# A change to a kernel

A Trainium2 kernel in raw Bass. Each change is traced through the code before it is run; then its result is given, and at the end why.

## The inputs

From the reference program:

~~~python
kernel_name = 'mk_early_fusion_embed_d1_tok_img256_r4_d23538'
~~~

The reference program's inputs, by name, type and shape:

~~~text
x: float32 [64, 1, 128, 128]
x_txt: int32 [64, 32]
L0_tok_W: float32 [7, 64]
L0_tok_b: float32 [64]
L0_txt_leaf_ids: int32 [2048, 8]
L0_txt_op_ids: int32 [2048, 7]
L0_txt_comp_emb: float32 [256, 64]
L0_txt_op_emb: float32 [64, 64]
L0_txt_W_bin: float32 [192, 64]
L0_txt_b_bin: float32 [64]
L0_txt_gamma: float32 [64]
L0_txt_beta: float32 [64]
L0_attn_Wqkv: float32 [3, 64, 192]
L0_attn_Wproj: float32 [64, 64]
L0_attn_bproj: float32 [64]
L0_ffn_gamma: float32 [64]
L0_ffn_beta: float32 [64]
L0_ffn_Wr: float32 [64, 8]
L0_ffn_br: float32 [8]
L0_ffn_W1: float32 [8, 64, 128]
L0_ffn_b1: float32 [8, 128]
L0_ffn_W2: float32 [8, 128, 64]
L0_ffn_b2: float32 [8, 64]
~~~

## The kernel

This version passes the check below. Parts that the changes do not touch are left out, as marked.

~~~python
from contextlib import ExitStack
import numpy as np
import concourse.bass as bass
from concourse import mybir
F32 = mybir.dt.float32
F32R = mybir.dt.float32r
BF16 = mybir.dt.bfloat16
I32 = mybir.dt.int32
U32 = mybir.dt.uint32
ALU = mybir.AluOpType
ACT = mybir.ActivationFunctionType
AX = mybir.AxisListType
P = 128
B = 64
D = 64
NTOK = 96
T = NTOK // 2
TXT_T = 16
CH = 4
NCH = T // CH
HALO = 3
DIL = (1, 2, 3)
ND = 3
KW = 3
EPS = 1e-5
EPS2 = EPS * EPS
IMG = 128
NG = 4
G8 = 8 * NG
NLEAF = 8
NOP = 7
NID = 16
SP = 16
TXT = 2048
VB = 512
NE = 8
HID = 128
NHT = 4
NEG = -1e30
def ap_of(view, dims):
    return bass.AP(tensor=view.tensor, offset=view.offset, ap=[list(view.ap[0]), *dims])
class Count:
    def __init__(self, sem):
        self.sem, self.base, self.n = sem, 0, 0
    def add(self, ins):
        ins.then_inc(self.sem, 1)
        self.n += 1
        return self.base + self.n
    def value(self):
        return self.base + self.n
    def enter(self, turns, per):
        self.outer, self.per, self.start = (self.base, self.n), per, self.base + self.n
        self.base, self.n = turns * per + self.start, 0
    def leave(self, turns):
        assert self.n == self.per, (self.n, self.per)
        self.base, self.n = self.start + turns * self.per, 0
def build(nc, x):
    ctx = ExitStack()
    with ctx:
        def sb(name, shape, dt=F32):
            return ctx.enter_context(nc.sbuf_tensor(name, shape, dt))
        def sem(name):
            return ctx.enter_context(nc.semaphore(name))
        PS = ctx.enter_context(nc.psum_tensor("PS", [P, 8, 512], F32))
        ident = sb("ident", [P, P])
        identb = sb("identb", [P, P], BF16)
        gt = sb("gt", [P, G8])
# ... lines 68 to 71 left out
        REG = (T + 2 * HALO) * 2 * ND * D
# ... lines 73 to 80 left out
        def late(*shape):
            n = int(np.prod(shape))
            v = imgf[:, taken[0]:taken[0] + n]
            taken[0] += n
            names = "abc"[:len(shape)]
            return v.rearrange(f"p ({' '.join(names)}) -> p {' '.join(names)}", **dict(zip(names, shape)))
# ... lines 87 to 136 left out
        r1 = sb("r1", [P, CH])
        prod = late(CH * ND * KW * D)
        lg = sb("lg", [P, CH, ND * KW])
        ex = sb("ex", [P, CH, ND * KW])
        at = sb("at", [P, CH, ND * KW])
        mx = sb("mx", [P, CH * ND])
        sm = sb("sm", [P, CH * ND])
# ... lines 144 to 164 left out
        b2p = sb("b2p", [96, NE * D], BF16)
        rl = sb("rl", [P, CH, NE])
        v8 = sb("v8", [P, CH, NE])
        i8 = sb("i8", [P, CH, NE], U32)
# ... lines 169 to 231 left out
        uv_done = sem("uv_done")
        uv_saved = sem("uv_saved")
# ... lines 234 to 238 left out
        at_ready = sem("at_ready")
        ap_ready = sem("ap_ready")
        apl_ready = sem("apl_ready")
        av_done = sem("av_done")
        sm_ready = sem("sm_ready")
# ... lines 244 to 247 left out
        z2tp_done = sem("z2tp_done")
        z2T_ready = sem("z2T_ready")
        lg_done = sem("lg_done")
        lg_used = sem("lg_used")
# ... lines 252 to 265 left out
        def apart(eng, s, value, addressed=False):
            if not isinstance(value, int):
                value = eng.snap(eng.to_reg(value))
            for _ in range(1 + addressed):
                eng.wait_ge(zeroed, 1)
            eng.wait_ge(s, value)
        def has(k, first, last):
            return not isinstance(k, int) or first <= k <= last
        def upto(k, n):
            return min(k + n, NCH) if isinstance(k, int) else k + n
        def window(n, buf, t0, i, first):
            d = DIL[i]
            return ap_of(buf[:, bass.ds(t0 + HALO - d, 1), first:first + 1], [[n, CH], [d * n, KW], [1, D]])
        def products(i):
            return ap_of(prod[:, CH * KW * D * i:CH * KW * D * i + 1], [[KW * D, CH], [D, KW], [1, D]])
        def logit_products(eng, k, i):
            u = ap_of(uv[:, bass.ds(k * CH + HALO, 1), D * i:D * i + 1], [[2 * ND * D, CH], [0, KW], [1, D]])
            return eng.tensor_tensor(products(i), u, window(D, zall, k * CH, i, 0), ALU.mult)
        def value_products(eng, k, i):
            a = ap_of(at[:, 0:1, KW * i:KW * i + 1], [[ND * KW, CH], [1, KW], [0, D]])
            return eng.tensor_tensor(products(i), a, window(2 * ND * D, uv, k * CH, i, D * (ND + i)), ALU.mult)
        LOOP = (3, NCH - 3)
        def turns(eng, turn, count=None):
            for k in range(LOOP[0]):
                before = count.value() if count else 0
                turn(k)
            if count:
                per = count.value() - before
                count.enter(0, per)
                first = count.start
            with eng.Fori(*LOOP) as k:
                if count:
                    count.base = (k - LOOP[0]) * per + first
                turn(k)
            if count:
                count.leave(LOOP[1] - LOOP[0])
            for k in range(LOOP[1], NCH + 2):
                turn(k)
        LOG = 2 * ND * D
        def chunk_of(n):
            if isinstance(n, int):
                return NCH - 1 if n == 0 else n - 1
            return n - 1
        @block.sync
        def _(sp):
            sp.dma_start(tok[:, :], x["tok"]).then_inc(ld_tok, 16)
            sp.dma_start(ident[:, :], x["ident"]).then_inc(ld_const, 16)
            sp.dma_start(gt[:, :], x["gt"]).then_inc(ld_const, 16)
            sp.dma_start(iota3[:, :], x["iota3"]).then_inc(ld_const, 16)
            sp.dma_start(iota8[:, :], x["iota8"]).then_inc(ld_const, 16)
            for i in range(4):
                sp.dma_start(img[:, 16 * i:16 * i + 16, :], x["img"][:, 16 * i:16 * i + 16, :])\
                  .then_inc(ld_img[i], 16)
            sp.dma_start(w1[0:D, :], x["w1"]).then_inc(ld_ffn, 16)
            sp.dma_start(w1[D:P, :], x["w1"]).then_inc(ld_ffn, 16)
            sp.dma_start(w2[:, :, :], x["w2"]).then_inc(ld_ffn, 16)
            for h in range(2):
                sp.dma_start(wr[D * h:D * h + D, :], x["wr"]).then_inc(ld_ffn, 16)
                sp.dma_start(fgc[D * h:D * h + D, :], col("fg")).then_inc(ld_ffn, 16)
                sp.dma_start(fbc[D * h:D * h + D, :], col("fb")).then_inc(ld_ffn, 16)
            sp.dma_start(brow[:, :], x["br"].rearrange("(a n) -> a n", a=1)).then_inc(ld_ffn, 16)
            sp.dma_start(b1[:, :], x["b1"]).then_inc(ld_ffn, 16)
            sp.wait_ge(zeroed, 2)
            for q in range(3):
                sp.dma_start(b2x[32 * q:32 * q + 1, :], x["b2"].rearrange("(a n) -> a n", a=1))\
                  .then_inc(ld_b2, 16)
            o = x["out"].rearrange("b (h t) d -> h b t d", h=2)
            def store(k):
                sp.wait_ge(out_ready, k + 1)
                for h in range(2):
                    sp.dma_start(o[h, :, bass.ds(k * CH, CH), :],
                                 hall[D * h:D * h + D, bass.ds(k * CH, CH), :]).then_inc(stored, 16)
            with sp.Fori(0, NCH) as k:
                store(k)
            sp.wait_ge(stored, 16 * 2 * NCH)
        @block.gpsimd
        def _(pool):
# ... lines 343 to 353 left out
            def root(out, var, scale, add, n, done):
                t = n_pw.add(pool.tensor_scalar(out, var, scale, add, ALU.mult, ALU.add))
                pool.wait_ge(pw, t)
                pool.tensor_tensor(out, out, nh[:, 0:n], ALU.pow).then_inc(done, 1)
# ... lines 358 to 363 left out
            LV = ((0, 8), (8, 4), (12, 2))
            def text(g, lv):
                a, n = LV[lv]
                apart(pool, ss_done[lv], g - lv + 1)
                root(rt[:, a:a + n], ss[:, a:a + n], 1.0 / D, EPS, n, rt_done[lv])
# ... lines 369 to 387 left out
            def norm1(n):
                apart(pool, var1, n + 1)
                root(r1[:, :], mm1[:, :, 1], 1.0, EPS, CH, rstd1)
            def bias(n):
                c = chunk_of(n)
                pool.wait_ge(zs_ready, n + 1)
                v = hall[:, bass.ds(c * CH, CH), :]
                pool.tensor_tensor(v, v, bproj[:, :].unsqueeze(1).to_broadcast([P, CH, D]), ALU.add)\
                    .then_inc(hb_ready, 1)
            def weighted(k):
                pool.wait_ge(wf_ready, k + 1)
                if not (isinstance(k, int) and k == 0):
                    pool.wait_ge(out_ready, k)
                for q in range(NE // 2):
# ... lines 402 to 404 left out
                    split = lambda v: v.rearrange("p (t e d) -> p t e d", t=CH, e=2)
                    i = pool.tensor_tensor(split(ysum[:, :] if q == 0 else y), split(y), w, ALU.mult)
                    if q > 0:
                        pool.wait_ge(pw, n_pw.add(i))
# ... lines 409 to 413 left out
            def turn(k):
                if has(k, 0, NCH - 1):
                    if has(k, 1, NCH):
                        pool.wait_ge(av_done, k)
                    pool.wait_ge(uv_saved, upto(k, 2) * CH)
                    apart(pool, zs_ready, upto(k, 3), True)
                    logit_products(pool, k, ND - 1).then_inc(sp_ready, 1)
                if has(k, 2, NCH + 1):
                    weighted(k - 2)
                if has(k, 0, NCH - 4):
                    norm1(k + 3)
                if has(k, 0, NCH - 1):
                    pool.wait_ge(uv_saved, upto(k, 3) * CH)
                    apart(pool, at_ready, k + 1, True)
                    value_products(pool, k, ND - 1).then_inc(apl_ready, 1)
                if has(k, 0, NCH - 1):
                    apart(pool, var2, k + 1)
                    root(r2[:, :], mm2[:, :, 1], 1.0 + EPS, EPS2, CH, rstd2)
                if has(k, 0, NCH - 4):
                    bias(k + 3)
            pool.wait_ge(ld_att, ATT_LOADS * 16)
# ... lines 435 to 441 left out
        def _(act):
# ... lines 443 to 460 left out
            def save_o1(q):
                act.wait_ge(o1_done, q + 1)
                act.copy(o1[:, :, 16 * q:16 * q + 16].rearrange("p g b -> p b g"),
                         PS[:, q, :].rearrange("p (b g) -> p b g", b=16)).then_inc(o1_saved, 1)
# ... lines 465 to 474 left out
            for i in range(6):
                act.wait_ge(emb_done, i + 1)
                parts = P if i < 2 else D
                act.copy(hall[0:parts, 8 * i:8 * i + 8, :],
                         PS[0:parts, i, :].rearrange("p (j d) -> p j d", d=D)).then_inc(emb_saved, 1)
# ... lines 480 to 483 left out
            def spread(v):
                for r in range(NLEAF + NOP):
                    s = r % 3
                    act.wait_ge(bc_done, v * 15 + r + 1)
                    if not (isinstance(v, int) and r < 3):
                        act.wait_ge(bc_used, v * 15 + r - 2)
                    act.copy(bcb[:, s, :], PS[:, s, :]).then_inc(bc_saved, 1)
# ... lines 491 to 493 left out
            def square(g, lv):
                a, n = ((0, 8), (8, 4), (12, 2))[lv]
                act.wait_ge(x_done[lv], g - lv + 1)
                if not (isinstance(g, int) and g - lv < 1):
                    act.wait_ge(ss_done[lv], g - lv)
                if lv == 0:
                    if not (isinstance(g, int) and g == 0):
                        act.wait_ge(z_done[0], g)
                    act.copy(x1s[:, :, :], PS[:, 4, :].rearrange("p (n d) -> p n d", d=D)).then_inc(x1_saved, 1)
                    act.wait_ge(x1_saved, g + 1)
                src = x1s[:, :, :].rearrange("p n d -> p (n d)") if lv == 0 else \
                    (PS[:, 5, 0:256] if lv == 1 else PS[:, 6, 0:128])
                act.activation(sq[:, a:a + n, :], src.rearrange("p (n d) -> p n d", d=D), ACT.Square)\
                    .then_inc(sq_done[lv], 1)
            def save_zt(g, lv):
                act.wait_ge(zt_done[lv], g - lv)
                if lv == 0:
                    act.copy(z1T[:, :, :], PS[:, 0, :].rearrange("p (n q) -> p n q", n=4)).then_inc(zt_saved[0], 1)
                else:
                    act.copy(z2T_[:, :, :], PS[:, 1, 0:256].rearrange("p (n q) -> p n q", n=2)).then_inc(zt_saved[1], 1)
            def text(g, do):
                if "x0" in do:
                    square(g, 0)
                if "t1" in do:
                    save_zt(g, 0)
                if "t2" in do:
                    save_zt(g, 1)
                for lv in (1, 2):
                    if f"x{lv}" in do:
                        square(g, lv)
            text(0, TEXT_STEPS[0])
            text(1, TEXT_STEPS[1])
            with act.Fori(2, 8) as g:
                text(g, TEXT_ALL)
            text(8, TEXT_STEPS[8])
            text(9, TEXT_STEPS[9])
            def save_zT(n):
                act.wait_ge(ztp_done, n + 1)
                if not (isinstance(n, int) and n == 0):
                    act.wait_ge(uv_done, n * CH)
                act.copy(zT[:, :, :], PS[:, 0, :].rearrange("p (t n) -> p t n", t=CH)).then_inc(zT_ready, 1)
            def save_uv(n, some):
                for t in some:
                    act.wait_ge(uv_done, n * CH + t + 1)
                    act.copy(uv[:, bass.ds(chunk_of(n) * CH + HALO + t, 1), :],
                             PS[:, (1, 7)[t % 2], 0:2 * ND * D].unsqueeze(1)).then_inc(uv_saved, 1)
            def norm1(n):
                save_zT(n)
                save_uv(n, range(CH))
            def gelu(k, e):
                act.wait_ge(h_done, k * NE + e + 1)
                if not (isinstance(k, int) and k == 0 and e < NHT):
                    act.wait_ge(y2_done, k * NE + e - NHT + 1)
                act.activation(hT[:, e % NHT, :, :], PS[:, 2 + e % 2, :].rearrange("p (t n) -> p t n", t=CH),
                               ACT.Gelu, bias=b1[:, e:e + 1]).then_inc(h_saved, 1)
            def save_y(k, q):
                act.wait_ge(y2_done, k * NE + 2 * q + 2)
                if not (isinstance(k, int) and k == 0):
                    act.wait_ge(y_used, (k - 1) * (NE // 2) + q + 1)
                act.copy(ybuf[:, q, :], PS[:, 4 + q % 2, :]).then_inc(y_saved, 1)
            def turn(k):
                now, ex_, n1 = has(k, 0, NCH - 1), has(k, 1, NCH), has(k, 0, NCH - 4)
                if ex_:
                    for e in range(3):
                        gelu(k - 1, e)
                if now:
                    act.wait_ge(sm_ready, k + 1)
                    act.activation(ex[:, :, :], lg[:, :, :], ACT.Tanh, scale=0.5).then_inc(ex_ready, 1)
                if ex_:
                    gelu(k - 1, 3)
                    save_y(k - 1, 0)
                    act.wait_ge(dm_ready, k)
                    act.activation(th[:, :], dm[:, :], ACT.Tanh, scale=0.5).then_inc(th_ready, 1)
                    gelu(k - 1, 4)
                    save_y(k - 1, 1)
                    gelu(k - 1, 5)
                if n1:
                    save_zT(k + 3)
                    save_uv(k + 3, (0, 1))
                if ex_:
                    gelu(k - 1, 6)
                    save_y(k - 1, 2)
                if n1:
                    save_uv(k + 3, (2, 3))
                if ex_:
                    gelu(k - 1, 7)
                if now:
                    act.wait_ge(z2tp_done, k + 1)
                    act.copy(z2T[:, :, :], PS[:, 0, :].rearrange("p (t n) -> p t n", t=CH)).then_inc(z2T_ready, 1)
                if ex_:
                    save_y(k - 1, 3)
            norm1(0)
            v0 = ND * D
            act.wait_ge(uv_saved, CH)
            act.copy(uv[D:P, 0:HALO, v0:], uv[0:D, T:T + HALO, v0:])
            norm1(1)
            act.wait_ge(uv_saved, 2 * CH)
            act.copy(uv[0:D, T + HALO:, v0:], uv[D:P, HALO:2 * HALO, v0:]).then_inc(halo_v, 1)
            norm1(2)
            act.wait_ge(ffn_ready, 1)
            turns(act, turn)
        @block.tensor
        def _(pe):
            def mm(out, lhsT, rhs, start, stop):
                return pe.matmul(out, lhsT, rhs, start=start, stop=stop, skip_group_check=True)
            def rows_transformed(q):
                pe.wait_ge(ld_img[q], 16)
                for b in range(16):
                    i = mm(PS[:, q, G8 * b:G8 * b + G8], img[:, 16 * q + b, :], gt[:, :], True, True)
                i.then_inc(o1_done, 1)
            pe.wait_ge(ld_const, 64)
            pe.wait_ge(consts, 1)
            for q in range(3):
                rows_transformed(q)
            pe.wait_ge(zc_ready, 1)
            for c in range(2):
                i = pe.transpose(PS[0:D, 6, P * c:P * c + P], zc[:, c, :], ident[:, :])
            i.then_inc(zct_done, 1)
            pe.wait_ge(wc_ready, 1)
            pe.wait_ge(zct_saved, 1)
            pe.wait_ge(ld_txt, TXT_LOADS * 16)
            for c in range(2):
                mm(PS[:, 5, P * c:P * c + D], zcT[:, c, :], wg[0:D, 0, :], True, True)
                mm(PS[:, 5, P * c + D:P * c + P], zcT[:, c, :], wg[0:D, 2, :], True, True)
            for h in range(2):
                o = PS[D * h:D * h + D, 5, 4 * D:5 * D]
                mm(o, opT[:, :], wall[0:D, 1, :], True, False)
                mm(o, tbc[:, :].to_broadcast([P, D]), wall[:, 0, :], False, False)
                i = mm(o, ones[:, 0:D], wall[0:1, 3, :], False, True)
            i.then_inc(tab_done, 1)
            pe.wait_ge(ld_att, ATT_LOADS * 16)
            for i in range(ND):
                for h in range(2):
                    o = PS[D * h:D * h + D, 7, :]
                    mm(o[:, D * i:D * i + D], wqkvT[:, i, 0, :], wqkvT[:, i, 1, :], True, True)
                    last = mm(o[:, D * (ND + i):D * (ND + i) + D], wqkvT[:, i, 2, :], wproj[:, :], True, True)
            last.then_inc(mv_done, 1)
            rows_transformed(3)
            pe.wait_ge(o1_saved, 4)
            pe.wait_ge(tab_ready, 1)
            for g in range(NG):
                for r in range(8):
                    half, i8_ = (0, r) if r < 6 else (1, r - 6)
                    c = (i8_ % 4) * P + g * G8
                    i = mm(PS[D * half:D * half + D, 4 + i8_ // 4, c:c + G8], o1[:, 8 * g + r, :], gt[:, :], True, True)
            i.then_inc(y_done, 1)
            pe.wait_ge(ya_ready, 1)
            pe.wait_ge(mv_ready, 1)
            for i in range(6):
                n = P if i < 2 else D
                q = i // 4
                c = (i % 4) * P
                last = pe.transpose(PS[0:D, 6 + q, c:c + n],
                                    ya[0:n, 8 * i:8 * i + 8, :].rearrange("p j m -> p (j m)"), ident[0:n, 0:n])
                if i in (3, 5):
                    last.then_inc(yt_done, 1)
            pe.wait_ge(ld_emb, 128)
            for i in range(6):
                if i % 4 == 0:
                    pe.wait_ge(yt_saved, (2, 3)[i // 4])
                n = P if i < 2 else D
                mm(PS[0:n, i, :], yt[:, i, 0:n], wbd[:, :, :].rearrange("p j d -> p (j d)"), True, True)\
                    .then_inc(emb_done, 1)
            pe.wait_ge(ld_ffn, FFN_LOADS * 16)
            for e in range(NE):
                mm(PS[:, 7, e:e + 1], w1[0:D, HID * e:HID * e + HID], fbc[0:D, :], True, True)
            mm(PS[:, 7, NE:2 * NE], fbc[0:D, :].to_broadcast([D, P]), wr[0:D, :], True, False)
            mm(PS[:, 7, NE:2 * NE], ones[:, :], brow[:, :], False, True).then_inc(bias_done, 1)
            pe.wait_ge(idb_ready, 1)
            pe.wait_ge(emb_saved, 6)
# ... lines 664 to 670 left out
            def spread(v):
                for r in range(NLEAF + NOP):
                    if not (isinstance(v, int) and r < 3):
                        apart(pe, bc_saved, v * 15 + r - 2, True)
                    mm(PS[:, r % 3, :], identb[0:NID, r:r + 1].to_broadcast([NID, P]),
                       idsT[:, bass.ds(v * VB, VB)], True, True).then_inc(bc_done, 1)
            spread(0)
            with pe.Fori(1, 4) as v:
                spread(v)
            def text(g, do):
                if "x0" in do:
                    if not (isinstance(g, int) and g == 0):
                        pe.wait_ge(x1_saved, g)
                    for s in range(2):
                        at_ = lambda r: r[:, bass.ds((g * 2 + s) * P, P)]
                        for k in range(4):
                            o = PS[:, 4, D * (4 * s + k):D * (4 * s + k) + D]
                            first = True
                            for side in range(2):
                                for c in range(2):
                                    for part in range(3):
                                        mm(o, at_(onehot[:, 2 * (2 * k + side) + c, :]),
                                           tab[:, part, P * c + D * side:P * c + D * side + D], first, False)
                                        first = False
                            for part in range(2):
                                i = mm(o, at_(onehot_op[:, k, :]), opab[:, part, :], False, part == 1)
                    i.then_inc(x_done[0], 1)
                if "t1" in do:
                    pe.wait_ge(z_done[0], g)
                    for n in range(4):
                        i = pe.transpose(PS[:, 0, P * n:P * n + P],
                                         z1[:, 2 * n:2 * n + 2, :].rearrange("p n d -> p (n d)"), ident[:, :])
                    i.then_inc(zt_done[0], 1)
                if "t2" in do:
                    pe.wait_ge(z_done[1], g - 1)
                    for n in range(2):
                        i = pe.transpose(PS[:, 1, P * n:P * n + P],
                                         z2[:, 2 * n:2 * n + 2, :].rearrange("p n d -> p (n d)"), ident[:, :])
                    i.then_inc(zt_done[1], 1)
                if "x1" in do:
                    pe.wait_ge(zt_saved[0], g)
                    for s in range(2):
                        for k in range(2):
                            n = 2 * s + k
                            o = PS[:, 5, D * n:D * n + D]
                            mm(o, z1T[:, n, :], wg[:, 0, :], True, False)
                            for part in range(2):
                                i = mm(o, onehot_op[:, 4 + k, bass.ds((g * 2 - 2 + s) * P, P)],
                                       opab[:, part, :], False, part == 1)
                    i.then_inc(x_done[1], 1)
                if "x2" in do:
                    pe.wait_ge(zt_saved[1], g - 1)
                    if not (isinstance(g, int) and g == 2):
                        pe.wait_ge(z_done[2], g - 2)
                    for s in range(2):
                        o = PS[:, 6, D * s:D * s + D]
                        mm(o, z2T_[:, s, :], wg[:, 0, :], True, False)
                        for part in range(2):
                            i = mm(o, onehot_op[:, 6, bass.ds((g * 2 - 4 + s) * P, P)], opab[:, part, :], False, part == 1)
                    i.then_inc(x_done[2], 1)
            pe.wait_ge(bc_used, 60)
            text(0, TEXT_STEPS[0])
            text(1, TEXT_STEPS[1])
            with pe.Fori(2, 8) as g:
                text(g, TEXT_ALL)
            text(8, TEXT_STEPS[8])
            text(9, TEXT_STEPS[9])
            def transpose1(n):
                pe.wait_ge(zs_ready, n + 1)
                if not (isinstance(n, int) and n < 4):
                    pe.wait_ge(z2T_ready, n - 3)
                for t in range(CH):
                    i = pe.transpose(PS[:, 0, P * t:P * t + P], zs[:, t, :, :].rearrange("p a d -> p (a d)"), ident[:, :])
                i.then_inc(ztp_done, 1)
            def project(n, some):
                pe.wait_ge(zT_ready, n + 1)
                for t in some:
                    if not (isinstance(n, int) and n == 0 and t < 2):
                        pe.wait_ge(uv_saved, n * CH + t - 1)
                    o = PS[:, (1, 7)[t % 2], 0:2 * ND * D]
                    mm(o, zT[:, t, :], mvh[:, :], True, False)
                    mm(o, zT[:, t, :], mvl[:, :], False, True).then_inc(uv_done, 1)
            def transpose2(k):
                pe.wait_ge(z2s_ready, k + 1)
                for t in range(CH):
                    i = pe.transpose(PS[:, 0, P * t:P * t + P], z2s[:, t, :, :].rearrange("p a d -> p (a d)"), ident[:, :])
                i.then_inc(z2tp_done, 1)
            def logits(k):
                pe.wait_ge(z2T_ready, k + 1)
                if not (isinstance(k, int) and k == 0):
                    pe.wait_ge(lg_used, k)
                for t in range(CH):
                    o = PS[:, 1, LOG + NE * t:LOG + NE * t + NE]
                    mm(o, z2T[:, t, :], wrh[:, :], True, False)
                    i = mm(o, z2T[:, t, :], wrl[:, :], False, True)
                i.then_inc(lg_done, 1)
            def hidden(k, e):
                o = PS[:, 2 + e % 2, :]
                z = z2T[:, :, :].rearrange("p t n -> p (t n)")
                if e < 2 and not (isinstance(k, int) and k == 0):
                    pe.wait_ge(h_saved, k * NE + e - 1)
                mm(o, w1h[:, HID * e:HID * e + HID], z, True, False)
                mm(o, w1l[:, HID * e:HID * e + HID], z, False, True).then_inc(h_done, 1)
            def expert(k, e):
                q = e // 2
                pe.wait_ge(h_saved, k * NE + e + 1)
                if e + 2 < NE:
                    hidden(k, e + 2)
                if e % 2 == 0:
                    if not (isinstance(k, int) and k == 0 and q < 2):
                        pe.wait_ge(y_saved, k * (NE // 2) + q - 1)
                    mm(PS[:, 4 + q % 2, :], onesb[:, :],
                       b2p[:, 2 * D * q:2 * D * q + 2 * D].unsqueeze(1).to_broadcast([96, CH, 2 * D]), True, False)
                for t in range(CH):
                    c = (2 * t + e % 2) * D
                    i = mm(PS[:, 4 + q % 2, c:c + D], hT[:, e % NHT, t, :], w2[:, e, :], False, e % 2 == 1)
                i.then_inc(y2_done, 1)
            def add_values(k):
                o = PS[:, 6, 0:CH * D].rearrange("p (t d) -> p t d", d=D)
                for i in (1, 2):
                    pe.wait_ge((ap_ready, apl_ready)[i - 1], k + 1)
                    for j in range(KW):
                        v = products(i).rearrange("p t k d -> p k t d")[:, j, :, :]
                        last = mm(o, ident[:, :], v, i == 1 and j == 0, i == ND - 1 and j == KW - 1)
                last.then_inc(av_done, 1)
            def turn(k):
                now, ex_, n1 = has(k, 0, NCH - 1), has(k, 1, NCH), has(k, 0, NCH - 4)
                if ex_:
                    logits(k - 1)
                    hidden(k - 1, 0)
                    hidden(k - 1, 1)
                    for e in range(5):
                        expert(k - 1, e)
                if now:
                    add_values(k)
                if n1:
                    transpose1(k + 3)
                    project(k + 3, (0, 1))
                if ex_:
                    for e in range(5, 7):
                        expert(k - 1, e)
                if n1:
                    project(k + 3, (2, 3))
                if now:
                    transpose2(k)
                if ex_:
                    expert(k - 1, 7)
            pe.wait_ge(mv_ready, 1)
            for n in range(3):
                transpose1(n)
                project(n, range(CH))
            pe.wait_ge(ffn_ready, 1)
            turns(pe, turn)
        @block.vector
        def _(dve):
            own = Count(vec)
            def after(t, bare=False, addressed=False):
                (apart(dve, vec, t, addressed) if bare else dve.wait_ge(vec, t))
            dve.memset(wall[:, :, :], 0.0).then_inc(zeroed, 1)
            dve.memset(b2x[:, :], 0.0).then_inc(zeroed, 1)
            dve.memset(wbd[:, :, :], 0.0).then_inc(zeroed, 1)
            dve.memset(ones[:, :], 1.0)
            dve.memset(onesb[:, :], 1.0)
            own.add(dve.memset(opab[D:P, 1, :], 0.0))
            own.add(dve.memset(b2p[:, :], 0.0))
            own.add(dve.memset(ya[:, :, 7:8], 1.0))
            own.add(dve.memset(zall[0:D, 0:HALO, :], 0.0))
            own.add(dve.memset(zall[D:P, T + HALO:, :], 0.0))
            dve.wait_ge(ld_const, 64)
            dve.tensor_copy(identb[:, :], ident[:, :]).then_inc(consts, 1)
            dve.wait_ge(ld_txt, TXT_LOADS * 16)
            for c in range(2):
                t = own.add(dve.bn_stats(stc[:, c, :], comp[:, c, :]))
            after(t)
            for c in range(2):
                i = dve.bn_aggr(mvc[:, c, :], stc[:, c, :])
            i.then_inc(vc_ready, 1)
            t = own.add(dve.tensor_reduce(wsum[:, :], wall[:, :, :], AX.X, ALU.add))
            after(t)
            t = own.add(dve.tensor_scalar(wsum[:, :], wsum[:, :], 1.0 / D, None, ALU.mult))
# ... lines 851 to 889 left out
            y = PS[:, 4:6, :].rearrange("p a n -> p (a n)")
            for n, half in ((6, 0), (2, 1)):
                p0 = D * half
                for g2 in range(2):
                    dst = bass.AP(tensor=ya[:, :, :].tensor, offset=ya[p0:p0 + D, 0:1, 2 * g2:2 * g2 + 1].offset,
# ... lines 895 to 925 left out
            def spread(v):
                for r in range(NLEAF + NOP):
                    s = r % 3
                    dve.wait_ge(bc_saved, v * 15 + r + 1)
                    if r < NLEAF:
                        for c in range(2):
                            i = dve.tensor_scalar(onehot[:, 2 * r + c, bass.ds(v * VB, VB)], bcb[:, s, :],
                                                  iota3[:, c:c + 1], None, ALU.is_equal)
                    else:
                        i = dve.tensor_scalar(onehot_op[:, r - NLEAF, bass.ds(v * VB, VB)], bcb[:, s, :],
                                              iota3[:, 2:3], None, ALU.is_equal)
                    i.then_inc(bc_used, 1)
# ... lines 938 to 941 left out
            LV = ((0, 8, 4), (8, 4, 5), (12, 2, 6))
            def sums(g, lv):
                a, n, _ = LV[lv]
                dve.wait_ge(sq_done[lv], g - lv + 1)
                dve.tensor_reduce(ss[:, a:a + n], sq[:, a:a + n, :], AX.X, ALU.add).then_inc(ss_done[lv], 1)
            def scaled(g, lv):
                a, n, bank = LV[lv]
                dve.wait_ge(rt_done[lv], g - lv + 1)
                src = x1s[:, :, :] if lv == 0 else PS[:, bank, 0:n * D].rearrange("p (n d) -> p n d", d=D)
                if lv < 2:
                    z = z1 if lv == 0 else z2
                    if not (isinstance(g, int) and g - lv < 1):
                        dve.wait_ge(zt_done[lv], g - lv)
                    dve.tensor_tensor(z[:, :, :], src, rt[:, a:a + n].unsqueeze(2).to_broadcast([P, n, D]), ALU.mult)\
# ... lines 956 to 968 left out
            def text(g, do):
                for lv in range(3):
                    if f"x{lv}" in do:
                        sums(g, lv)
                for lv in range(3):
                    if f"x{lv}" in do:
                        scaled(g, lv)
# ... lines 976 to 985 left out
            def tiles(c):
                return bass.ds(c * CH, CH)
            def stats1(n):
                c = chunk_of(n)
                for t_ in range(CH):
                    t = own.add(dve.bn_stats(st1[:, t_, :], hall[:, bass.ds(c * CH + t_, 1), :].squeeze(1)))
                after(t, True)
                for t_ in range(CH):
                    i = dve.bn_aggr(mm1[:, t_, :], st1[:, t_, :])
                i.then_inc(var1, 1)
            def z1_(n):
                c = chunk_of(n)
                dve.wait_ge(rstd1, n + 1)
                if not (isinstance(n, int) and n == 0):
                    dve.wait_ge(ztp_done, n)
                for t_ in range(CH):
# ... lines 1002 to 1005 left out
                z = zall[:, bass.ds(c * CH + HALO, CH), :]
                t = own.add(dve.tensor_copy(zs[:, :, 0, :].bitcast(F32R), z))
                after(t)
                dve.tensor_tensor(zs[:, :, 1, :], z, zs[:, :, 0, :], ALU.subtract).then_inc(zs_ready, 1)
            def scores(k):
                dve.wait_ge(uv_saved, upto(k, 2) * CH)
                for i in range(ND):
                    if i < ND - 1:
                        after(own.add(logit_products(dve, k, i)))
                    else:
                        dve.wait_ge(sp_ready, k + 1)
                    t = own.add(dve.tensor_reduce(lg[:, :, KW * i:KW * i + KW], products(i), AX.X, ALU.add))
                after(t)
                l3 = lg[:, :, :].rearrange("p t (i k) -> p (t i) k", k=KW)
                t = own.add(dve.tensor_reduce(mx[:, :], l3, AX.X, ALU.max))
                after(t)
                dve.tensor_tensor(l3, l3, mx[:, :].unsqueeze(2).to_broadcast([P, CH * ND, KW]), ALU.subtract)\
                    .then_inc(sm_ready, 1)
            def attend(k):
                dve.wait_ge(ex_ready, k + 1)
                e3 = ex[:, :, :].rearrange("p t (i k) -> p (t i) k", k=KW)
                a3 = at[:, :, :].rearrange("p t (i k) -> p (t i) k", k=KW)
                t = own.add(dve.tensor_scalar(at[:, :, :], ex[:, :, :], -1.0, 1.0, ALU.mult, ALU.add))
                after(t)
                t = own.add(dve.reciprocal(at[:, :, :], at[:, :, :]))
                after(t)
                t = own.add(dve.scalar_tensor_tensor(ex[:, :, :], ex[:, :, :], 1.0, at[:, :, :], ALU.add, ALU.mult))
                after(t)
                t = own.add(dve.tensor_reduce(sm[:, :], e3, AX.X, ALU.add))
                after(t)
                t = own.add(dve.reciprocal(rs[:, :], sm[:, :]))
                after(t)
                dve.tensor_tensor(a3, e3, rs[:, :].unsqueeze(2).to_broadcast([P, CH * ND, KW]), ALU.mult)\
                    .then_inc(at_ready, 1)
                dve.wait_ge(at_ready, k + 1)
                dve.wait_ge(uv_saved, upto(k, 3) * CH)
                for i in range(ND - 1):
                    t = own.add(value_products(dve, k, i))
                after(t)
                half = prod[:, CH * KW * D:2 * CH * KW * D]
                dve.tensor_tensor(half, half, prod[:, 0:CH * KW * D], ALU.add).then_inc(ap_ready, 1)
            def stats2(k):
                dve.wait_ge(hb_ready, upto(k, 2))
                dve.wait_ge(av_done, k + 1)
                h = hall[:, tiles(k), :]
                t = own.add(dve.tensor_tensor(h, h, PS[:, 6, 0:CH * D].rearrange("p (t d) -> p t d", d=D), ALU.add))
                after(t, True, True)
                for t_ in range(CH):
                    t = own.add(dve.bn_stats(st2[:, t_, :], hall[:, bass.ds(k * CH + t_, 1), :].squeeze(1)))
                after(t, True)
                for t_ in range(CH):
                    i = dve.bn_aggr(mm2[:, t_, :], st2[:, t_, :])
                i.then_inc(var2, 1)
            def z2_(k):
                dve.wait_ge(rstd2, k + 1)
                if not (isinstance(k, int) and k == 0):
                    dve.wait_ge(z2tp_done, k)
                for t_ in range(CH):
                    t = own.add(dve.tensor_scalar(z32[:, t_, :], hall[:, bass.ds(k * CH + t_, 1), :].squeeze(1),
                                                  mm2[:, t_, 0:1], r2[:, t_:t_ + 1], ALU.subtract, ALU.mult))
                after(t)
                t = own.add(dve.tensor_copy(z2s[:, :, 0, :].bitcast(F32R), z32[:, :, :]))
                after(t)
                dve.tensor_tensor(z2s[:, :, 1, :], z32[:, :, :], z2s[:, :, 0, :], ALU.subtract).then_inc(z2s_ready, 1)
            def top2(k):
                dve.wait_ge(lg_done, k + 1)
                t = own.base + own.n
                dve.tensor_tensor(rl[:, :, :], PS[:, 1, LOG:LOG + CH * NE].rearrange("p (t e) -> p t e", e=NE),
                                  br[:, :].unsqueeze(1).to_broadcast([P, CH, NE]), ALU.add).then_inc(lg_used, 1)
                apart(dve, lg_used, k + 1)
                for t_ in range(CH):
                    t = own.add(dve.max(v8[:, t_, :], rl[:, t_, :]))
                after(t)
                dve.tensor_tensor(dm[:, :], v8[:, :, 1], v8[:, :, 0], ALU.subtract).then_inc(dm_ready, 1)
                for t_ in range(CH):
                    t = own.add(dve.max_index(i8[:, t_, :], v8[:, t_, :], rl[:, t_, :]))
                after(t)
                t = own.add(dve.tensor_copy(i8f[:, :, :], i8[:, :, 0:2]))
                after(t)
                io = iota8[:, :].unsqueeze(1).to_broadcast([P, CH, NE])
                own.add(dve.tensor_tensor(se1[:, :, :], io, i8f[:, :, 0:1].to_broadcast([P, CH, NE]), ALU.is_equal))
                t = own.add(dve.tensor_tensor(se2[:, :, :], io, i8f[:, :, 1:2].to_broadcast([P, CH, NE]), ALU.is_equal))
            def weights(k):
                dve.wait_ge(th_ready, k + 1)
                own.add(dve.tensor_scalar(tw[:, :, 0], th[:, :], -0.5, 0.5, ALU.mult, ALU.add))
                t = own.add(dve.tensor_scalar(tw[:, :, 1], th[:, :], 0.5, 0.5, ALU.mult, ALU.add))
                after(t)
                own.add(dve.tensor_tensor(se1[:, :, :], se1[:, :, :], tw[:, :, 0:1].to_broadcast([P, CH, NE]), ALU.mult))
                t = own.add(dve.tensor_tensor(se2[:, :, :], se2[:, :, :], tw[:, :, 1:2].to_broadcast([P, CH, NE]), ALU.mult))
                after(t)
                if not (isinstance(k, int) and k == 0):
                    dve.wait_ge(y_used, k * (NE // 2))
                dve.tensor_tensor(wf[:, :, :], se1[:, :, :], se2[:, :, :], ALU.add).then_inc(wf_ready, 1)
            def combine(k):
                dve.wait_ge(ysum_done, k + 1)
                h = hall[:, tiles(k), :]
                dve.tensor_tensor(h, h, ysum[:, :].rearrange("p (t e d) -> p t e d", t=CH, e=2)[:, :, 0, :], ALU.add)\
                    .then_inc(out_ready, 1)
            dve.wait_ge(emb_saved, 6)
            dve.wait_ge(z_done[2], 8)
            stats1(0)
            z1_(0)
            dve.wait_ge(zs_ready, 1)
            dve.tensor_copy(zall[D:P, 0:HALO, :], zall[0:D, T:T + HALO, :]).then_inc(halo_z, 1)
            stats1(1)
# ... lines 1111 to 1119 left out
            def turn(k):
                now, ex_ = has(k, 0, NCH - 1), has(k, 1, NCH)
                if now:
                    scores(k)
                if ex_:
                    top2(k - 1)
                if has(k, 0, NCH - 4):
                    stats1(k + 3)
                if now:
                    attend(k)
                if has(k, 0, NCH - 4):
                    z1_(k + 3)
                if ex_:
                    weights(k - 1)
                if now:
                    stats2(k)
                if has(k, 2, NCH + 1):
                    combine(k - 2)
                if now:
                    z2_(k)
            turns(dve, turn, own)
TXT_LOADS = 12
ATT_LOADS = 3
FFN_LOADS = 11
TEXT_ALL = ("t1", "t2", "x0", "x1", "x2")
TEXT_STEPS = {0: ("x0",), 1: ("t1", "x0", "x1"), 8: ("t1", "t2", "x1", "x2"), 9: ("t2", "x2")}
def operators():
    s = 0.7071067811865476
    def haar(n, sign):
        m = np.zeros((n // 2, n))
        m[np.arange(n // 2), 2 * np.arange(n // 2)] = s
        m[np.arange(n // 2), 2 * np.arange(n // 2) + 1] = sign * s
        return m
    def resize(n):
        f = n / 8
        at = (np.arange(8) + 0.5) * f - 0.5
        w = np.maximum(0, 1 - np.abs(at[:, None] - np.arange(n)[None, :]) / f)
        return w / w.sum(1, keepdims=True)
# ... lines 1158 to 1160 left out
def kernel(x, x_txt, L0_tok_W, L0_tok_b, L0_txt_leaf_ids, L0_txt_op_ids, L0_txt_comp_emb, L0_txt_op_emb,
# ... lines 1162 to 1165 left out
    A = np.asarray
    cat = np.concatenate
    leaf, op = A(L0_txt_leaf_ids), A(L0_txt_op_ids)
    arrays = {
# ... lines 1170 to 1179 left out
        "w2": A(L0_ffn_W2).transpose(1, 0, 2), "b2": A(L0_ffn_b2).reshape(-1),
        "ident": np.eye(P, dtype=np.float32), "gt": operators(),
        "iota3": np.stack([np.arange(P), np.arange(P) + P, np.arange(P) % D], 1).astype(np.float32),
        "iota8": np.tile(np.arange(NE, dtype=np.float32), (P, 1)),
# ... lines 1184 to 1186 left out
    tensors = {n: nc.dram_tensor(f"in_{n}", a.shape, mybir.dt.from_np(a.dtype), kind="ExternalInput").ap()
               for n, a in arrays.items()}
    tensors["out"] = nc.dram_tensor("out_0", (B, NTOK, D), F32, kind="ExternalOutput").ap()
# ... lines 1190 to 1193 left out
~~~

## The check

Each version is built for the chip and then run in the instruction-level simulator with its race detector on. The run must end, and the outputs must be finite and agree with the reference within bounds. A version can fail by a data race, a semaphore race, a deadlock, NaN or inf, wrong values, a read of memory that it has not written, or a refusal by the build. The simulator fills memory that was never written with NaN and refuses most reads of bytes that still belong to an earlier tile.

## Change 1, to the kernel above

~~~diff
--- before.py
+++ after.py
@@ -554,8 +554,12 @@
             def turn(k):
                 now, ex_, n1 = has(k, 0, NCH - 1), has(k, 1, NCH), has(k, 0, NCH - 4)
                 if ex_:
-                    for e in range(3):
-                        gelu(k - 1, e)
+                    gelu(k - 1, 0)
+                    gelu(k - 1, 1)
+                if has(k, 1, NCH - 3):
+                    save_uv(k + 2, (2, 3))
+                if ex_:
+                    gelu(k - 1, 2)
                 if now:
                     act.wait_ge(sm_ready, k + 1)
                     act.activation(ex[:, :, :], lg[:, :, :], ACT.Tanh, scale=0.5).then_inc(ex_ready, 1)
@@ -573,9 +577,6 @@
                 if ex_:
                     gelu(k - 1, 6)
                     save_y(k - 1, 2)
-                if n1:
-                    save_uv(k + 3, (2, 3))
-                if ex_:
                     gelu(k - 1, 7)
                 if now:
                     act.wait_ge(z2tp_done, k + 1)
@@ -756,7 +757,6 @@
                     i = pe.transpose(PS[:, 0, P * t:P * t + P], z2s[:, t, :, :].rearrange("p a d -> p (a d)"), ident[:, :])
                 i.then_inc(z2tp_done, 1)
             def logits(k):
-                pe.wait_ge(z2T_ready, k + 1)
                 if not (isinstance(k, int) and k == 0):
                     pe.wait_ge(lg_used, k)
                 for t in range(CH):
@@ -787,18 +787,25 @@
                 i.then_inc(y2_done, 1)
             def add_values(k):
                 o = PS[:, 6, 0:CH * D].rearrange("p (t d) -> p t d", d=D)
-                for i in (1, 2):
-                    pe.wait_ge((ap_ready, apl_ready)[i - 1], k + 1)
+                for i in range(ND):
+                    if i < ND - 1:
+                        pe.wait_ge(ap_ready, k * (ND - 1) + i + 1)
+                    else:
+                        pe.wait_ge(apl_ready, k + 1)
                     for j in range(KW):
                         v = products(i).rearrange("p t k d -> p k t d")[:, j, :, :]
-                        last = mm(o, ident[:, :], v, i == 1 and j == 0, i == ND - 1 and j == KW - 1)
+                        last = mm(o, ident[:, :], v, i + j == 0, i == ND - 1 and j == KW - 1)
                 last.then_inc(av_done, 1)
             def turn(k):
                 now, ex_, n1 = has(k, 0, NCH - 1), has(k, 1, NCH), has(k, 0, NCH - 4)
                 if ex_:
-                    logits(k - 1)
+                    pe.wait_ge(z2T_ready, k)
                     hidden(k - 1, 0)
                     hidden(k - 1, 1)
+                if has(k, 1, NCH - 3):
+                    project(k + 2, (2, 3))
+                if ex_:
+                    logits(k - 1)
                     for e in range(5):
                         expert(k - 1, e)
                 if now:
@@ -809,8 +816,6 @@
                 if ex_:
                     for e in range(5, 7):
                         expert(k - 1, e)
-                if n1:
-                    project(k + 3, (2, 3))
                 if now:
                     transpose2(k)
                 if ex_:
@@ -1040,10 +1045,7 @@
                 dve.wait_ge(at_ready, k + 1)
                 dve.wait_ge(uv_saved, upto(k, 3) * CH)
                 for i in range(ND - 1):
-                    t = own.add(value_products(dve, k, i))
-                after(t)
-                half = prod[:, CH * KW * D:2 * CH * KW * D]
-                dve.tensor_tensor(half, half, prod[:, 0:CH * KW * D], ALU.add).then_inc(ap_ready, 1)
+                    value_products(dve, k, i).then_inc(ap_ready, 1)
             def stats2(k):
                 dve.wait_ge(hb_ready, upto(k, 2))
                 dve.wait_ge(av_done, k + 1)
~~~

### Trace

1. The hunks in order.
 - ACT `turn`: `save_uv(k + 3, (2, 3))` leaves the middle of turns 0..8. `save_uv(k + 2, (2, 3))` enters after `gelu(k - 1, 1)` for k in 1..NCH-3. Touches `uv`, PSUM banks 1 and 7, `uv_done`, `uv_saved`.
 - ACT `turn`: the old call is removed, and `gelu(k - 1, 7)` now follows `save_y(k - 1, 2)`.
 - PE `logits`: loses `pe.wait_ge(z2T_ready, k + 1)`. Touches bank 1 columns 384..415.
 - PE `add_values`: three products instead of two, `ap_ready` counted two per chunk. Touches bank 6 and `prod`.
 - PE `turn`: waits `z2T_ready, k`, then hidden 0 and 1, then `project(k + 2, (2, 3))`, then logits.
 - PE `turn`: the old `project(k + 3, (2, 3))` is removed.
 - DVE `attend`: the half-sum is removed, and each of two value products increments `ap_ready`.

2. Coverage of the moved work. T = 48 and NCH = 12, so the Python turns are 0..2, the loop covers 3..8, and the tail is 9..13. The old calls ran at k = 0..8 with n = 3..11. The new ones run at k = 1..9 with n = 3..11. Inside the loop `has` returns True, and 3..8 lies within 1..9. At k = 9 the tail does n = 11. Every tile is projected and saved once, in the order n=3 (0,1), n=3 (2,3), n=4 (0,1). `has(k, 1, NCH - 3)` closes this.

3. Can the later saves hang a waiter? DVE `scores(k)` wants `upto(k, 2) * CH`. At k = 1 that is 12, met by n = 0..2. At k = 5 it is 28, meaning n up to 6, finished in ACT turn 4. `attend(5)` wants 32, so n = 7 must be complete, and it is saved in ACT turn 5 right after two gelus. Those need only hidden 0 and 1. `attend(9)` wants 48, met by n = 11 in turn 9. In PE turn 5, `project(7, (2, 3))` needs `zT_ready` 8 from ACT turn 4 and `uv_saved` 29 and 30, also from turn 4. No cycle appears.

4. Is `zT` overwritten too early? `save_zT(k + 3)` waits for `uv_done >= (k + 3) * CH`. At k = 5 that is 32, the last project of n = 7, which PE issues earlier in turn 5. The copy therefore cannot precede the read.

5. Bank 0 and `z2T`. `transpose2(k)` must follow the ACT read of the previous content. `project(k + 3, (0, 1))` still waits `zT_ready` k+4 first for k up to 8. From k = 9 the new `pe.wait_ge(z2T_ready, k)` covers the previous z2T copy. That wait also precedes hidden and logits, so removing it inside `logits` leaves `z2T` itself correctly written before use.

6. Value sum. DVE increments `ap_ready` after each product. Chunk 0 gives 1 and 2, chunk 5 gives 11 and 12, and PE waits `k * 2 + i + 1` = 11 and 12. Only DVE increments it, in queue order. The start flag is true at i = j = 0 only and the stop flag at i = j = 2, so nine products accumulate over the same 256 columns in bank 6, with no other group between them. Column order and operand dtype are as for the former two groups.

7. Does the direct PE read of `products(0)` race with its next write? The next writer is DVE `scores(k + 1)`. Before that, `stats2(k)` waits `av_done, k + 1`, incremented by the last matmul. The same line guards `products(1)`, and GPSIMD waits `av_done, k` before product 2. The removed `after(t)` ordered only the half-sum. `own` drops two counts per turn alike in every full turn, and `per` is measured from turn 2, so the register base stays consistent.

8. Bank 1 now has to be followed closely. Its users are `project` with t = 0, 2 (columns 0..383), ACT `save_uv` of those tiles, `logits` (columns 384..415), and DVE `top2`. Before the change, `logits(k - 1)` waited `z2T_ready` k. ACT increments that to k at the end of turn k-1, after `save_uv(k + 2, (2, 3))`, so the wait also put the logits after ACT's bank 1 read.

9. Does any wait do so now? Take k = 1. PE waits `z2T_ready` 1 and runs hidden 0 and 1. `project(3, (2, 3))` then follows: t = 2 waits `uv_saved >= 13`, writes bank 1, and makes `uv_done` 15. Tile t = 3 waits `uv_saved >= 14`, writes bank 7, and makes `uv_done` 16. Both thresholds are met by tiles 0 and 1 of n = 3, saved in turn 0. Next, `logits(0)` has no `lg_used` wait, since k == 0, and writes `PS[:, 1, LOG + ...]`. ACT's read of tile 2 from bank 1 waits only `uv_done >= 15` and would make `uv_saved` 15. PE waits for no value of 15 before logits.

10. Middle trip, k = 5: `project(7, ...)` waits 29 and 30, while the ACT read of tile 2 produces 31. `logits(4)` waits `lg_used` 4, which comes from DVE `top2(3)` in turn 4 and says nothing about the ACT read in turn 5. Last trip, k = 9: the waits are 45 and 46, the read produces 47, and logits(8) waits `lg_used` 8. The read is unordered there too. ACT may still be in `gelu(k - 1, 1)` when PE reaches logits, so its copy can fall on the logits matmuls.

11. Disjoint columns do not help. The PSUM page of the Trainium skill says that TensorE writing while ScalarE reads one bank and quadrant collides, disjoint columns included, and that the guard must be by bank. Both accesses span all 128 partitions.

12. A second pair follows. `top2(k - 1)` on DVE reads bank 1 after `lg_done` k, and nothing makes it wait for the ACT copy of tile 2 either. That page also counts two reads by different engines as a collision. The new project t = 2 against the older `top2(k - 2)` read is closed: `add_values(k - 1)` waited for `ap_ready`, which DVE produces after that read.

13. Has-written bits: project and logits each finish their two-matmul groups before the other starts on bank 1, so no partial sum is lost. Values would come out right absent the collision.

14. Weighing. Coverage, counts, `prod` reuse, `zT` and bank 0 all close. The fault is bank 1: PE logits against ACT's save of tile 2, with no ordering wait in turns 1 through 9. No deadlock or value fault precedes it. The expected failure is a PSUM bank race at the first such turn. The remaining doubt is whether the detector treats disjoint columns of one bank as a conflict.

Verdict before the run: it fails with a data race (chance of passing: 8 in 100).

### Result

The version failed with a data race.

~~~text
PsumBankConflict: PSUM bank conflict (core 0): Activation READ(PS) and the earlier PE WRITE(PS) both use PSUM bank 1, partitions 0-31, and nothing orders them: the earlier instruction is PE instruction #1379 and engine Activation is only synchronized with PE instructions through #1369.
Prior Instruction I-2527 :  PE Matmult out=[dt.float32@PS_set+920:[[4096, 128], [1, 8]]] in=[dt.float32r@wrl_set:[[8, 128], [1, 8]], dt.float32r@z2T_set+384:[[512, 128], [1, 128]]] start_tensor_calc=False stop_tensor_calc=True tile_size=(128, 128) tile_position=(0, 0)  update:S[lg_done]++1
Current Instruction I-945 : ACT TensorCopy wait:S[uv_done]>=15 out=[dt.float32@reg_set+4992:[[20736, 128], [1, 384]]] in=[dt.float32@PS_set+512:[[4096, 128], [1, 384]]]  update:S[uv_saved]++1
~~~

## Trying a fix

Step 9 found this: `uv_done` 15 marks ACT's copy of tile 2, chunk 3, in turn 1, and `PS+920` is column 408 of bank 1, written by `logits(0)`. PE must wait for that copy, `uv_saved` 15, before logits; this also orders step 12's `top2` read.

~~~diff
--- before.py
+++ after.py
@@ -805,4 +805,5 @@
                 if has(k, 1, NCH - 3):
                     project(k + 2, (2, 3))
+                    pe.wait_ge(uv_saved, (k + 2) * CH + 3)
                 if ex_:
                     logits(k - 1)
~~~

The wait asks for 15, 31 and 47 at k = 1, 5 and 9, exactly the tile 2 copies. ACT needs only hidden 0 and 1 and the projections before that copy, all queued ahead of the wait, so no cycle forms. Turns 10 to 12 skip it, and `lg_done` carries the order to DVE. The remaining risk is a fault elsewhere in the change, such as the nine-product sum with its two `ap_ready` counts. Chance of passing: 90 in 100.

The patched version passed the check.

The patched version passed, not run on a chip. It cures the fault; PE gives up starting logits and experts 0 and 1 while ACT still copies tile 2. "chunk 3" is false: n = 3 is chunk 2. "must wait" overlooks moving logits to another bank. "needs only hidden 0 and 1" omits earlier-turn signals such as `y2_done` 29 and 30 at k = 5. The nine-product sum passed only together with the rest.

## Why change 1 failed

The deciding rule is in the PSUM page of the Trainium skill: two engines on one bank and quadrant at once collide, even at disjoint columns. Before the change, ACT saved tile 2 ahead of the `z2T` copy, so PE's wait for `z2T_ready` covered that read as well. The wait taken out of `logits` has the same value as the new one in `turn`; neither covers a save that now runs in turn k, after that signal. A chip would be harmed whenever the accesses overlap.

The trace in hindsight. The forecast was right. Step 9 decided it, and step 8 names the lost protection correctly. One sentence of step 3 is too narrow: for k of 2 and more, `gelu(k - 1, 0)` and `gelu(k - 1, 1)` need not only hidden 0 and 1 but also wait for `y2_done` (29 and 30 at k = 5), which experts 4 and 5 of the chunk before raise in PE's previous turn, so the finding of no cycle stands. The recounts hold: thresholds 13 and 14 at k = 1, 29 and 30 at k = 5, 45 and 46 at k = 9, and two `ap_ready` counts per chunk. The result settles the doubt of step 14: disjoint columns of one bank are treated as a conflict. The second pair of step 12 was not reported by itself; in the patched version `lg_done` comes after PE's wait for the copy, so `top2` follows ACT's read of tile 2. The deciding steps 8 to 10 rest on printed lines; that only DVE increments `ap_ready`, in step 6, could not be checked on the left-out ones.

To carry over. When an engine's PSUM read is moved past the signal that another engine waits on, check every access by another engine to that bank in the same quadrants, other columns included, for a wait that the old position supplied unnoticed.
